# A change to a kernel

A Trainium2 kernel in Tile for eight cores. Each change is traced through the code before it is run; then its result is given, and at the end why.

## The inputs

From the reference program:

~~~python
kernel_name = 'mk_prb_d1_jaxref_r8_7cb9b8'
~~~

The reference program's inputs, by name, type and shape, before any split over the cores:

~~~text
L0_attn_x: bfloat16 [32, 256, 128]
L0_attn_nm_w1: bfloat16 [128, 128]
L0_attn_nm_b1: bfloat16 [128]
L0_attn_nm_w2: bfloat16 [128, 128]
L0_attn_nm_b2: bfloat16 [128]
L0_attn_q_w: bfloat16 [128, 128]
L0_attn_q_b: bfloat16 [128]
L0_attn_k_w: bfloat16 [128, 128]
L0_attn_k_b: bfloat16 [128]
L0_attn_v_w: bfloat16 [128, 128]
L0_attn_v_b: bfloat16 [128]
L0_ffn_gate_w: bfloat16 [16, 128]
L0_ffn_expert_bias: bfloat16 [16]
L0_ffn_w_gate: bfloat16 [16, 128, 128]
L0_ffn_w_up: bfloat16 [16, 128, 128]
L0_ffn_w_down: bfloat16 [16, 128, 128]
L0_ffn_shared_gate_w: bfloat16 [128, 128]
L0_ffn_shared_up_w: bfloat16 [128, 128]
L0_ffn_shared_down_w: bfloat16 [128, 128]
~~~

## The kernel

This version passes the check below.

~~~python
import concourse.bass as bass
import concourse.tile as tile
from concourse import mybir
from concourse.libnrt import PhysicalAddress
from concourse.replica_groups import get_dma_mask_from_physical, logical_to_physical_core_id
F32 = mybir.dt.float32
BF = mybir.dt.bfloat16
ALU = mybir.AluOpType
ACT = mybir.ActivationFunctionType
AX = mybir.AxisListType
ENG = mybir.EngineType
P = 128
D = 128
NE = 16
NT = 8
NC = 2
CT = 4
CH = 512
NEG = -1.0e30
EPS = 1e-5
ROUTE = 2.826
def input_shard_spec():
    return {"L0_attn_x": (("core_a", "core_b", "hbm"), None, None)}
def _full(t):
    return t[tuple(slice(None) for _ in t.shape)]
def _route(arm, src_rank, dst_rank):
    base = arm.logical - arm.logical % 8
    node = arm.pa.node_id
    src = logical_to_physical_core_id(base + src_rank, node)
    dst = logical_to_physical_core_id(base + dst_rank, node)
    pa = PhysicalAddress.from_phys(dst, node)
    return pa, get_dma_mask_from_physical(src, dst)
def kernel(tc: tile.TileContext, ins: dict, outs: list) -> None:
    nc = tc.nc
    out = outs[0]
    A = lambda n: _full(ins["L0_attn_" + n])
    Fn = lambda n: _full(ins["L0_ffn_" + n])
    from contextlib import ExitStack
    with ExitStack() as es:
        cst = es.enter_context(tc.tile_pool(name="cst", bufs=1))
        wk = es.enter_context(tc.tile_pool(name="wk", bufs=3))
        dr = es.enter_context(tc.tile_pool(name="dr", bufs=1, space=bass.MemoryType.DRAM))
        ps = es.enter_context(tc.tile_pool(name="ps", bufs=1, space=bass.MemoryType.PSUM))
        es.enter_context(tc.manual_schedule())
        def bank(tag, dt=F32, n=512, p=P):
            return ps.tile([p, n], dt, name="b" + tag, tag=tag, bufs=2)
        x_sb = cst.tile([P, NT, D], BF, name="x_sb")
        xd = A("x").flatten_outer_dims().rearrange("(t p) d -> p t d", t=NT)
        aw = cst.tile([P, 5, D], BF, name="aw")
        w1, w2, qw, kw, vw = [aw[:, i, :] for i in range(5)]
        gw_n = cst.tile([NE, D], BF, name="gw_n")
        brow = cst.tile([3, D], BF, name="brow")
        vrow = cst.tile([1, D + NE], BF, name="vrow")
        warm = cst.tile([1, 1], F32, name="warm")
        nc.vector.memset(warm[:], 1.0)
        nc.scalar.activation(out=warm[:], in_=warm[:], func=ACT.Sqrt)
        shw = cst.tile([P, 3, D], BF, name="shw")
        names = [("shared_gate_w", "w_gate"), ("shared_up_w", "w_up"), ("shared_down_w", "w_down")]
        wt = [cst.tile([P, NE, D], BF, name=f"wt{k}") for k in range(3)]
        def wdma(k, q):
            src = Fn(names[k][1])[8 * q:8 * q + 8].rearrange("e i d -> (e i) d")
            dst = wt[k][:, 8 * q:8 + 8 * q, :].rearrange("p e i -> p (e i)").unsqueeze(1)
            nc.sync.dma_start_transpose(out=dst, in_=src)
        for t in (0, 2):
            nc.sync.dma_start(out=x_sb[:, t:t + 2, :], in_=xd[:, t:t + 2, :])
        nc.sync.dma_start(out=x_sb[:, 4:8, :], in_=xd[:, 4:8, :])
        nc.scalar.dma_start(out=qw, in_=A("q_w")[:, :])
        nc.scalar.dma_start(out=kw, in_=A("k_w")[:, :])
        nc.scalar.dma_start(out=vw, in_=A("v_w")[:, :])
        nc.scalar.dma_start(out=vrow[:, 0:D], in_=A("v_b").unsqueeze(0))
        nc.sync.dma_start(out=w1, in_=A("nm_w1")[:, :])
        for k in range(2):
            nc.sync.dma_start(out=shw[:, k, :], in_=Fn(names[k][0])[:, :])
        wdma(0, 0)
        wdma(1, 0)
        nc.sync.dma_start(out=shw[:, 2, :], in_=Fn(names[2][0])[:, :])
        wdma(2, 0)
        xm = cst.tile([P, CT, 2 * D], BF, name="xm")
        nc.sync.dma_start(out=xm[:], in_=A("x").flatten_outer_dims().rearrange("(b p j) d -> p b (j d)", b=CT, j=2))
        for k in range(3):
            wdma(k, 1)
        idf = cst.tile([P, P], F32, name="idf")
        nc.vector.memset(idf[:], 0.0)
        mhalf = cst.tile([P, CT], F32, name="mhalf")
        nc.gpsimd.memset(mhalf[:], -0.5)
        eps_t = cst.tile([P, 1], F32, name="eps_t")
        nc.gpsimd.memset(eps_t[:], EPS)
        wz = cst.tile([P, CH], BF, name="wz")
        nc.vector.memset(wz[:], 0.0)
        ones2 = cst.tile([P, P], BF, name="ones2")
        nc.gpsimd.memset(ones2[:], 1.0)
        ones = cst.tile([1, P], BF, name="ones")
        nc.gpsimd.memset(ones[:], 1.0)
        nc.gpsimd.affine_select(out=idf[:], in_=idf[:], compare_op=ALU.not_equal, fill=1.0,
                                base=0, pattern=[[-1, P]], channel_multiplier=1)
        idb = cst.tile([P, P], BF, name="idb")
        nc.vector.tensor_copy(out=idb[:], in_=idf[:])
        nc.gpsimd.dma_start(out=w2, in_=A("nm_w2")[:, :])
        for i, n in enumerate(["nm_b1", "nm_b2", "q_b"]):
            nc.gpsimd.dma_start(out=brow[i:i + 1, :], in_=A(n).unsqueeze(0))
        nc.gpsimd.dma_start(out=gw_n[:], in_=Fn("gate_w")[:, :])
        nc.gpsimd.dma_start(out=vrow[:, D:D + NE], in_=Fn("expert_bias").unsqueeze(0))
        KW = 160
        masks = []
        for s in range(2):
            mk = cst.tile([P, KW], F32, name=f"mask{s}")
            nc.vector.memset(mk[:], 0.0)
            masks.append(mk)
        KS = 352
        pz = cst.tile([P, 3 * 512 + 2 * KS], BF, name="pz")
        pz5 = pz[:, 0:4 * 512].rearrange("p (b k) -> p b k", b=4)
        nc.vector.memset(pz5[:, :, KW:KS], 0.0)
        def pzt(t):
            return pz[:, t * 256:(t + 1) * 256]
        wb = bank("y")
        def spin(k, n=CH):
            for _ in range(k):
                nc.tensor.matmul(wb[:, 0:n], lhsT=wz[:, 0:P], rhs=wz[:, 0:n], start=True, stop=True, skip_group_check=True)
        xh = cst.tile([P, NC, CH], BF, name="xh")
        xl = cst.tile([P, NC, CH], BF, name="xl")
        xb = cst.tile([P, CT, 2 * D], F32, name="xb")
        ebias = cst.tile([P, NE], F32, name="ebias")
        ct_dr = dr.tile([NC, NE, CH], BF, name="ct_dr")
        cb = [cst.tile([P, NE, CH], BF, name=f"cb{c}") for c in range(NC)]
        scale = 1.0 / float(D) ** 0.5
        S = [dict() for _ in range(NC)]
        def tl(c, shape, dt, name):
            t = cst.tile(shape, dt, name=f"{name}{c}")
            S[c][name] = t
            return t
        wts = cst.tile([P, 3, D], BF, name="wts")
        st = cst.tile([P, NT, 6], F32, name="st")
        mv = cst.tile([P, NT, 2], F32, name="mv")
        sd = cst.tile([P, NT], F32, name="sd")
        rs = cst.tile([P, NT], F32, name="rs")
        xn = cst.tile([P, NT, D], F32, name="xn")
        def stats(t0, t1):
            for t in range(t0, t1):
                nc.vector.bn_stats(out=st[:, t, :], in_=x_sb[:, t, :])
                if t > t0:
                    nc.vector.bn_aggr(out=mv[:, t - 1, :], in_=st[:, t - 1, :])
            nc.vector.bn_aggr(out=mv[:, t1 - 1, :], in_=st[:, t1 - 1, :])
        nm = cst.tile([P, NT], F32, name="nm")
        def xnorm_pool(t):
            nc.gpsimd.tensor_scalar(out=xn[:, t, :], in0=x_sb[:, t, :], scalar1=nm[:, t:t + 1],
                                    scalar2=rs[:, t:t + 1], op0=ALU.add, op1=ALU.mult)
        def xnorm(t, eng):
            eng.tensor_scalar(out=xn[:, t, :], in0=x_sb[:, t, :], scalar1=mv[:, t, 0:1],
                              scalar2=rs[:, t:t + 1], op0=ALU.subtract, op1=ALU.mult)
        def trans(c):
            tp = bank("g")
            for t in range(CT):
                nc.tensor.transpose(tp[:, t * P:(t + 1) * P], xn[:, c * CT + t, :], idf[:])
            nc.scalar.copy(out=xh[:, c, :], in_=tp[:])
            return tp
        def low(c, tp):
            nc.vector.tensor_tensor(out=xl[:, c, :], in0=tp[:], in1=xh[:, c, :], op=ALU.subtract)
        def hid_hi(c):
            hp = bank("p")
            nc.tensor.matmul(hp[:], lhsT=w1, rhs=xh[:, c, :], start=True, stop=False)
            return hp
        def hid_lo(c, hp):
            nc.tensor.matmul(hp[:], lhsT=w1, rhs=xl[:, c, :], start=False, stop=True)
            hT = tl(c, [P, CH], BF, "hT")
            nc.scalar.activation(out=hT[:], in_=hp[:], func=ACT.Relu, bias=bcf[:, 0:1])
        def gate_mm(c, tag):
            gp = bank(tag)
            for t in range(CT):
                sl = slice(t * P, (t + 1) * P)
                o = gp[:, t * NE:(t + 1) * NE]
                nc.tensor.matmul(o, lhsT=xh[:, c, sl], rhs=gwt[:], start=(t == 0), stop=False, skip_group_check=True)
                nc.tensor.matmul(o, lhsT=xl[:, c, sl], rhs=gwt[:], start=False, stop=True, skip_group_check=True)
            sg = tl(c, [P, CT, NE], F32, "sg")
            nc.scalar.activation(out=sg[:].rearrange("p t e -> p (t e)"), in_=gp[:, 0:CT * NE], func=ACT.Tanh, scale=0.5)
        def gate_sel(c):
            sg = S[c]["sg"]
            eng = nc.vector if c == 0 else nc.gpsimd
            eng.tensor_scalar(out=sg[:], in0=sg[:], scalar1=0.5, scalar2=0.5, op0=ALU.mult, op1=ALU.add)
            yield
            sel = tl(c, [P, CT, NE], F32, "sel")
            eng.tensor_tensor(out=sel[:], in0=sg[:], in1=ebias[:].unsqueeze(1).to_broadcast([P, CT, NE]), op=ALU.add)
            yield
            m8 = tl(c, [P, CT, 8], F32, "m8")
            rep = tl(c, [P, CT, NE], F32, "rep")
            for t in range(CT):
                nc.vector.max(out=m8[:, t, :], in_=sel[:, t, :])
            for t in range(CT):
                nc.vector.match_replace(out=rep[:, t, :], in_to_replace=m8[:, t, :], in_values=sel[:, t, :], imm_value=-3.0e38)
            yield
            nc.vector.scalar_tensor_tensor(out=rep[:], in0=rep[:], scalar=-2.9e38, in1=sg[:], op0=ALU.is_lt, op1=ALU.mult)
            yield
            sm = tl(c, [P, CT], F32, "sm")
            nc.vector.tensor_reduce(out=sm[:], in_=rep[:], axis=AX.X, op=ALU.add)
            yield
            nc.vector.reciprocal(out=sm[:], in_=sm[:])
            yield
            cw = tl(c, [P, CT, NE], BF, "cw")
            nc.vector.scalar_tensor_tensor(out=cw[:], in0=rep[:], scalar=ROUTE,
                                           in1=sm[:].unsqueeze(2).to_broadcast([P, CT, NE]), op0=ALU.mult, op1=ALU.mult)
            yield
            tb = bank("y", BF, 1024)
            for t in range(CT):
                nc.tensor.transpose(tb[0:NE, t * P:(t + 1) * P], cw[:, t, :], idb[:])
            if c == 0:
                nc.tensor.transpose(tb[:, 4 * P:5 * P], shw[:, 2, :], idb[:])
            yield
            ctt = tl(c, [NE, CH], BF, "ctt")
            nc.vector.tensor_copy(out=ctt[:], in_=tb[0:NE, 0:CH])
            if c == 0:
                nc.scalar.copy(out=wts[:, 2, :], in_=tb[:, 4 * P:5 * P])
            (nc.gpsimd if c == 0 else nc.sync).dma_start(out=ct_dr[c], in_=ctt[:])
            near = 6 if c == 0 else 0
            for e in range(near):
                nc.sync.dma_start(out=cb[c][:, e, :], in_=ctt[e:e + 1, :].unsqueeze(1).broadcast_to([1, P, CH]))
            for a, b in ((6, 9), (9, 12), (12, 16)) if c == 0 else ((0, 4), (4, 8), (8, 12), (12, 16)):
                nc.sync.dma_start(out=cb[c][:, a:b, :], in_=ct_dr[c][a:b].unsqueeze(0).broadcast_to([P, b - a, CH]))
            yield
        def step(g, n=1):
            for _ in range(n):
                next(g, None)
        def query(c):
            hT = S[c]["hT"]
            qp = bank("p")
            nc.tensor.matmul(qp[:], lhsT=a_hi[:], rhs=hT[:], start=True, stop=False)
            nc.tensor.matmul(qp[:], lhsT=a_lo[:], rhs=hT[:], start=False, stop=True)
            qT = tl(c, [P, CH], BF, "qT")
            nc.scalar.activation(out=qT[:], in_=qp[:], func=ACT.Identity, bias=cq[:])
        def value(c):
            hT = S[c]["hT"]
            vp = bank("p")
            for t in range(CT):
                nc.tensor.matmul(vp[:, t * P:(t + 1) * P], lhsT=hT[:, t * P:(t + 1) * P], rhs=wv[:],
                                 start=(t == 0), stop=True, skip_group_check=True)
            v = S[c]["v"]
            nc.scalar.copy(out=v[:, :, 0:D], in_=vp[:].rearrange("p (t d) -> p t d", t=CT))
        def score_mm(c, b, tag):
            hT, qT = S[c]["hT"], S[c]["qT"]
            sp = bank(tag)
            for s in range(2):
                t = 2 * b + s
                k0 = b * 256 + (96 if s else 0)
                nc.tensor.matmul(sp[:, s * KW:(s + 1) * KW], lhsT=qT[:, t * P:(t + 1) * P], rhs=hT[:, k0:k0 + KW],
                                 start=(s == 0), stop=True, skip_group_check=True)
            return sp
        def score_max(c, b, sp):
            mx = S[c]["mx"]
            for s in range(2):
                t = 2 * b + s
                junk = wk.tile([P, KW], F32, name="junk", bufs=2)
                nc.vector.tensor_tensor_reduce(out=junk[:], in0=sp[:, s * KW:(s + 1) * KW], in1=masks[s][:], scale=1.0,
                                               scalar=-3.0e38, op0=ALU.add, op1=ALU.max, accum_out=mx[:, t:t + 1])
        def score_diag(c, b):
            for t in (2 * b, 2 * b + 1):
                nc.gpsimd.tensor_scalar(out=S[c]["dg"][:, t, :], in0=idb[:], scalar1=S[c]["mx"][:, t:t + 1], scalar2=-1.0,
                                        op0=ALU.mult, op1=ALU.mult)
        def score_T(c, b, tag):
            hT, qT, dg = S[c]["hT"], S[c]["qT"], S[c]["dg"]
            sp = bank(tag)
            for k in range(2):
                o = sp[:, k * KW:(k + 1) * KW]
                q0 = b * 256 + (96 if k else 0)
                key = (2 * b + k) * P
                nc.tensor.matmul(o, lhsT=hT[:, key:key + P], rhs=qT[:, q0:q0 + KW], start=(k == 0), stop=False, skip_group_check=True)
                nc.tensor.matmul(o, lhsT=idb[:], rhs=mb[k][:], start=False, stop=False, skip_group_check=True)
                nc.tensor.matmul(o, lhsT=ones2[:], rhs=dg[:].rearrange("p t q -> p (t q)")[:, q0:q0 + KW],
                                 start=False, stop=True, skip_group_check=True)
            S[c][f"sT{b}"] = sp
        def soft_exp(c, b):
            o = (2 * c + b) * 512
            dst = pz[:, o:o + 2 * KS].rearrange("p (s k) -> p s k", s=2)[:, :, 0:KW]
            nc.scalar.activation(out=dst, in_=S[c][f"sT{b}"][:, 0:2 * KW].rearrange("p (s k) -> p s k", s=2), func=ACT.Exp, scale=scale)
        def attend(c, b):
            pv = bank("p")
            for t in range(2):
                for k in range(2):
                    nc.tensor.matmul(pv[:, t * (D + 1):(t + 1) * (D + 1)], lhsT=pzt(c * CT + 2 * b + k)[:, t::2], rhs=S[c]["v"][:, 2 * b + k, :],
                                     start=(t == 0 and k == 0), stop=(k == 1), skip_group_check=True)
            rv = cst.tile([P, 2], F32, name=f"rv{c}{b}")
            pw = pv[:, 0:2 * (D + 1)].rearrange("p (t d) -> p t d", t=2)
            nc.vector.reciprocal(out=rv[:], in_=pw[:, :, D])
            for t in range(2):
                o = xb[:, 2 * c + b, t * D:(t + 1) * D]
                nc.vector.scalar_tensor_tensor(out=o, in0=pw[:, t, 0:D], scalar=rv[:, t:t + 1], in1=o, op0=ALU.mult, op1=ALU.add)
        for c in range(NC):
            tl(c, [P, CT], F32, "mx")
            tl(c, [P, CT, P], BF, "dg")
            v = tl(c, [P, CT, D + 1], BF, "v")
        PIECES = [(0, 0, 4), (1, 0, 2), (1, 2, 2)]
        NP = len(PIECES)
        recv = [cst.tile([P, 8, n * D], BF, name=f"recv{m}") for m, (_, _, n) in enumerate(PIECES)]
        res = [cst.tile([P, n // 2, 2 * D], BF, name=f"res{m}") for m, (_, _, n) in enumerate(PIECES)]
        od = _full(out).flatten_outer_dims().rearrange("(r t) d -> r t d", r=8)
        cc = None
        def open_cc():
            nonlocal cc
            cc = es.enter_context(tc.collective(replica_groups=[list(range(8))], shared_outs=[r_[:] for r_ in recv], sems=NP + 1))
        yc = [None] * NP
        blocks = [(0, [0], (0, 0, 4)), (1, [0], (1, 0, 4))]
        for m, (c, ft, n) in enumerate(PIECES):
            per = CT // n
            for i in range(NE // per):
                ge = list(range(1 + per * i, 1 + per * (i + 1)))
                split = m == NP - 1 and ge[-1] == NE
                blocks += [(m, [e], PIECES[m]) for e in ge] if split else [(m, ge, PIECES[m])]
        NB = len(blocks)
        H = [None] * NB
        XC = [None] * NB
        BOTH = (21, 25, 31, 33)
        POOLED = [b for b in range(13, NB) if b == 13 or b % 2 == 0 or b in BOTH or b >= NB - 4]
        EVAC = [2, 3, 4, 5, 6] + [b for b in range(9, NB) if b != 12 and (b not in POOLED or b in BOTH)]
        def scale_in(b):
            m, ge, (c, ft, n) = blocks[b]
            N, W = n * P, len(ge) * n * P
            tok = slice(ft * P, ft * P + N)
            xc = wk.tile([P, CH], BF, name="xc", bufs=6)
            nc.gpsimd.tensor_tensor(out=xc[:, 0:W].rearrange("p (e t) -> p e t", t=N),
                                    in0=xh[:, c, tok].unsqueeze(1).to_broadcast([P, len(ge), N]),
                                    in1=cb[c][:, ge[0] - 1:ge[-1], tok], op=ALU.mult)
            XC[b] = xc
        UB = [None] * NB
        UP = [None] * NB
        def proj(b, k, o):
            m, ge, (c, ft, n) = blocks[b]
            N = n * P
            tok = slice(ft * P, ft * P + N)
            for i, e in enumerate(ge):
                src = XC[b][:, i * N:(i + 1) * N] if k == 1 and b in POOLED else xh[:, c, tok]
                nc.tensor.matmul(o[:, i * N:(i + 1) * N], lhsT=wt[k][:, e - 1, :] if e else wts[:, k, :], rhs=src,
                                 start=(i == 0), stop=True, skip_group_check=True)
        GP = [None] * NB
        def gate_proj(b):
            GP[b] = bank("g")
            proj(b, 0, GP[b])
        def up_mm(b, tag):
            UP[b] = bank(tag)
            proj(b, 1, UP[b])
        def gu(b, late=False):
            m, ge, (c, ft, n) = blocks[b]
            N, W = n * P, len(ge) * n * P
            tok = slice(ft * P, ft * P + N)
            if GP[b] is None:
                gate_proj(b)
            gp = GP[b]
            if UP[b] is None:
                up_mm(b, "u" if b % 2 == 0 or b < 13 else "p")
            up = UP[b]
            s = wk.tile([P, CH], BF, name="s", bufs=4)
            nc.scalar.activation(out=s[:, 0:W], in_=gp[:, 0:W], func=ACT.Silu)
            UB[b] = (s, up, W)
            if not late:
                uev(b)
        def uev(b):
            s, up, W = UB[b]
            if b in EVAC:
                u_ = wk.tile([P, CH], BF, name="ub", bufs=4)
                nc.scalar.copy(out=u_[:, 0:W], in_=up[:, 0:W])
                UB[b] = (s, u_, W)
        def hm(b, eng=nc.vector):
            s, u_, W = UB[b]
            if b == 1:
                h = cst.tile([P, CH], BF, name="hs")
            else:
                h = wk.tile([P, CH], BF, name="h", bufs=12)
            eng.tensor_tensor(out=h[:, 0:W], in0=s[:, 0:W], in1=u_[:, 0:W], op=ALU.mult)
            H[b] = h
        def resid(b):
            nc.gpsimd.tensor_tensor(out=xb[:, b, :], in0=xm[:, b, :], in1=bv[:], op=ALU.add)
        def combine(b, eng=nc.vector):
            m, ge, (c, ft, n) = blocks[b]
            if ge[0] == 0 or b in POOLED:
                return
            N, W = n * P, len(ge) * n * P
            h2 = wk.tile([P, CH], BF, name="h2", bufs=8)
            eng.tensor_tensor(out=h2[:, 0:W].rearrange("p (e t) -> p e t", t=N), in0=H[b][:, 0:W].rearrange("p (e t) -> p e t", t=N),
                              in1=cb[c][:, ge[0] - 1:ge[-1], ft * P:ft * P + N], op=ALU.mult)
            H[b] = h2
        def y_bank(m):
            if yc[m] is None:
                yc[m] = bank("y")
                return True
            return False
        def down(b):
            m, ge, (c, ft, n) = blocks[b]
            N = n * P
            if b == 1:
                return
            if b > 1 and m > 0 and yc[m] is None:
                y_bank(m)
                for t in range(n):
                    o = ((PIECES[m][1] + t) // 2) * 2 * P + t % 2
                    nc.tensor.matmul(yc[m][:, t * D:(t + 1) * D], lhsT=H[1][:, o:o + 2 * P - 1:2], rhs=wts[:, 2, :],
                                     start=(t == 0), stop=False, skip_group_check=True)
            first = y_bank(m)
            for i, e in enumerate(ge):
                for t in range(n):
                    o = i * N + (t // 2) * 2 * P + t % 2
                    nc.tensor.matmul(yc[m][:, t * D:(t + 1) * D], lhsT=H[b][:, o:o + 2 * P - 1:2], rhs=wt[2][:, e - 1, :] if e else wts[:, 2, :],
                                     start=(first and i == 0 and t == 0), stop=(e == NE), skip_group_check=True)
            if ge[-1] == NE:
                finish(m)
        def finish(m):
            c, ft, n = PIECES[m]
            N = n * P
            nb, b0 = n // 2, (c * CT + ft) // 2
            nc.vector.tensor_tensor(out=res[m][:], in0=yc[m][:, 0:n * D].rearrange("p (b e) -> p b e", b=nb),
                                    in1=xb[:, b0:b0 + nb, :], op=ALU.add)
            base = (c * CT + ft) * P
            groups = [(cc.sems[m], 1, 8)] if m < NP - 1 else [(cc.sems[m], 1, 5), (cc.sems[m + 1], 5, 8)]
            for arm in tc.SwitchCoreId(engines=[ENG.Pool, ENG.SP], n=128):
                r = arm.logical % 8
                if r == 0:
                    if m == 0:
                        cc.wait_entry_barrier(synchronizes=[r_[:] for r_ in recv])
                    for g, (sem, r0, r1) in enumerate(groups):
                        tot = sum(_route(arm, q, 0)[1].bit_count() for q in range(r0, r1))
                        cc.wait_inc(sem, tot, acquire=[recv[m][:, r0:r1, :]])
                        if g == 0:
                            nc.sync.dma_start(out=od[0, base:base + N].rearrange("(b p j) d -> p b (j d)", p=P, j=2), in_=res[m][:])
                        for b in range(nb):
                            for q0, q1 in ((1, 4), (4, 8)) if m < NP - 1 else ((r0, r1),):
                                nc.sync.dma_start(out=od[q0:q1, base + b * 256:base + (b + 1) * 256].rearrange("q (p j) d -> p q (j d)", j=2),
                                                  in_=recv[m][:, q0:q1, b * 2 * D:(b + 1) * 2 * D])
                else:
                    pa, mask = _route(arm, r, 0)
                    sem = [sm for sm, r0, r1 in groups if r0 <= r < r1][0]
                    cc.remote_dma(recv[m][:, r, :], res[m][:].rearrange("p b e -> p (b e)"), remote_sem=sem,
                                  pid=pa.pnc, routing_id=pa.rid, dma_engine_mask=mask)
        spin(7)
        t0 = bank("g", BF, 1024)
        nc.tensor.transpose(t0[:, 0:P], w2, idb[:])
        stats(0, 2)
        stats(2, 4)
        nc.gpsimd.tensor_scalar(out=nm[:, 0:CT], in0=mv[:, 0:CT, 0], scalar1=-1.0, scalar2=0.0, op0=ALU.mult, op1=ALU.add)
        nc.scalar.activation(out=sd[:, 0:CT], in_=mv[:, 0:CT, 1], func=ACT.Sqrt, bias=eps_t[:])
        nc.scalar.activation(out=warm[:], in_=warm[:], func=ACT.Silu)
        w2t = cst.tile([P, P], BF, name="w2t")
        nc.vector.tensor_copy(out=w2t[:], in_=t0[:, 0:P])
        spin(1)
        t1 = bank("g")
        nc.tensor.matmul(t1[:, 0:128], lhsT=qw, rhs=w2t[:], start=True, stop=True, skip_group_check=True)
        nc.tensor.matmul(t1[:, 128:256], lhsT=kw, rhs=w2t[:], start=False, stop=True, skip_group_check=True)
        nc.vector.reciprocal(out=rs[:, 0:CT], in_=sd[:, 0:CT])
        xnorm_pool(3)
        for t in (0, 1, 2):
            xnorm(t, nc.vector)
        t9 = bank("p", BF, 1024)
        nc.tensor.transpose(t9[:, 0:3], brow[:], idb[0:3, 0:3])
        nc.tensor.transpose(t9[:, 4:4 + NE], gw_n[:], idb[0:NE, 0:NE])
        bcf = cst.tile([P, 3], F32, name="bcf")
        nc.vector.tensor_copy(out=bcf[:], in_=t9[:, 0:3])
        bcol = cst.tile([P, 3], BF, name="bcol")
        nc.vector.tensor_copy(out=bcol[:], in_=t9[:, 0:3])
        gwt = cst.tile([P, NE], BF, name="gwt")
        nc.vector.tensor_copy(out=gwt[:], in_=t9[:, 4:4 + NE])
        tp0 = trans(0)
        t3 = bank("y")
        nc.tensor.matmul(t3[:, 128:256], lhsT=w2t[:], rhs=vw, start=True, stop=True, skip_group_check=True)
        nc.tensor.matmul(t3[:, 0:1], lhsT=qw, rhs=bcol[:, 1:2], start=False, stop=True, skip_group_check=True)
        t6 = bank("u", BF, 1024)
        for k in range(2):
            nc.tensor.transpose(t6[:, k * P:(k + 1) * P], shw[:, k, :], idb[:])
        b2r = cst.tile([P, P], BF, name="b2r")
        nc.gpsimd.tensor_copy(out=b2r[:], in_=bcol[:, 1:2].to_broadcast([P, P]))
        for s, mk in enumerate(masks):
            off = 32 * s
            nc.gpsimd.affine_select(out=mk[:], in_=mk[:], compare_op=ALU.is_ge, fill=NEG,
                                    base=32 - off, pattern=[[1, KW]], channel_multiplier=-1)
            nc.gpsimd.affine_select(out=mk[:], in_=mk[:], compare_op=ALU.is_ge, fill=NEG,
                                    base=32 + off, pattern=[[-1, KW]], channel_multiplier=1)
        mb = [cst.tile([P, KW], BF, name=f"mb{k}") for k in range(2)]
        for k in range(2):
            nc.gpsimd.tensor_copy(out=mb[k][:], in_=masks[k][:])
        for c in range(NC):
            nc.gpsimd.memset(S[c]["v"][:, :, D:D + 1], 1.0)
        wqk = cst.tile([P, 256], F32, name="wqk")
        nc.scalar.copy(out=wqk[:], in_=t1[:, 0:256])
        stats(4, 6)
        nc.vector.tensor_copy(out=wts[:, 0:2, :].rearrange("p k d -> p (k d)"), in_=t6[:, 0:2 * P])
        spin(1)
        hp0 = hid_hi(0)
        low(0, tp0)
        stats(6, 8)
        bq = cst.tile([P, 1], F32, name="bq")
        nc.vector.tensor_tensor(out=bq[:], in0=t3[:, 0:1], in1=bcf[:, 2:3], op=ALU.add)
        nc.vector.tensor_scalar(out=nm[:, CT:NT], in0=mv[:, CT:NT, 0], scalar1=-1.0, scalar2=None, op0=ALU.mult)
        nc.gpsimd.tensor_scalar(out=rs[:, CT:NT], in0=mv[:, CT:NT, 1], scalar1=EPS, scalar2=None, op0=ALU.add)
        nc.gpsimd.tensor_tensor(out=rs[:, CT:NT], in0=rs[:, CT:NT], in1=mhalf[:], op=ALU.pow)
        xnorm_pool(7)
        xnorm_pool(6)
        gu(0)
        hid_lo(0, hp0)
        gate_mm(0, "y")
        t2 = bank("p")
        nc.tensor.matmul(t2[:, 0:128], lhsT=wqk[:, 0:128], rhs=wqk[:, 128:256], start=True, stop=True, skip_group_check=True)
        nc.tensor.matmul(t2[:, 128:129], lhsT=wqk[:, 128:256], rhs=bq[:], start=False, stop=True, skip_group_check=True)
        gu(2)
        t4 = bank("p")
        nc.tensor.matmul(t4[:, 0:128], lhsT=b2r[:], rhs=vw, start=True, stop=False, skip_group_check=True)
        nc.tensor.matmul(t4[:, 0:128 + NE], lhsT=ones[:], rhs=vrow[:], start=False, stop=True, skip_group_check=True)
        g0, g1 = gate_sel(0), gate_sel(1)
        a_hi = cst.tile([P, P], BF, name="a_hi")
        nc.vector.tensor_copy(out=a_hi[:], in_=t2[:, 0:128])
        a_lo = cst.tile([P, P], BF, name="a_lo")
        nc.vector.tensor_tensor(out=a_lo[:], in0=t2[:, 0:128], in1=a_hi[:], op=ALU.subtract)
        cq = cst.tile([P, 1], F32, name="cq")
        nc.vector.tensor_copy(out=cq[:], in_=t2[:, 128:129])
        nc.vector.tensor_copy(out=ebias[:], in_=t4[:, 128:128 + NE])
        step(g0, 2)
        for t in (4, 5):
            xnorm(t, nc.vector)
        step(g0, 1)
        hm(0)
        bv = cst.tile([P, 2 * D], F32, name="bv")
        nc.vector.tensor_copy(out=bv[:, 0:D], in_=t4[:, 0:128])
        wv = cst.tile([P, P], BF, name="wv")
        nc.vector.tensor_copy(out=wv[:], in_=t3[:, 128:256])
        query(0)
        gu(3, late=True)
        tp1 = trans(1)
        uev(3)
        hm(2, nc.gpsimd)
        step(g0, 4)
        hp1 = hid_hi(1)
        low(1, tp1)
        gu(1)
        sp0 = score_mm(0, 0, "p")
        hid_lo(1, hp1)
        score_max(0, 0, sp0)
        score_diag(0, 0)
        step(g0, 1)
        gate_mm(1, "y")
        step(g0, 1)
        hm(3)
        gu(4)
        hm(1)
        query(1)
        sp1 = score_mm(0, 1, "p")
        score_max(0, 1, sp1)
        step(g1, 2)
        score_diag(0, 1)
        gu(5)
        hm(4)
        gu(6)
        sp0 = score_mm(1, 0, "p")
        sp1 = score_mm(1, 1, "p")
        score_T(0, 0, "y")
        score_max(1, 0, sp0)
        score_diag(1, 0)
        score_max(1, 1, sp1)
        score_diag(1, 1)
        hm(5)
        score_T(0, 1, "y")
        for b in (7, 8):
            gate_proj(b)
            up_mm(b, "u")
        score_T(1, 0, "p")
        score_T(1, 1, "p")
        nc.gpsimd.tensor_copy(out=bv[:, D:2 * D], in_=bv[:, 0:D])
        nc.scalar.activation(out=warm[:], in_=warm[:], func=ACT.Exp)
        for c in range(NC):
            for b in range(2):
                soft_exp(c, b)
        open_cc()
        gu(7)
        gu(8)
        down(0)
        hm(6)
        combine(2)
        combine(3)
        resid(2)
        resid(3)
        combine(4, nc.gpsimd)
        combine(6, nc.gpsimd)
        resid(0)
        resid(1)
        down(2)
        down(3)
        step(g1, 1)
        combine(5)
        up_mm(9, "p")
        up_mm(10, "p")
        down(5)
        down(4)
        step(g1, 4)
        scale_in(13)
        gu(9)
        hm(7)
        combine(7)
        down(6)
        gu(10)
        hm(8)
        step(g1, 2)
        combine(8)
        gu(11)
        hm(9)
        extra = {
            12: [lambda: value(0)],
            14: [lambda: attend(0, 0)],
            16: [lambda: attend(0, 1)],
            18: [lambda: value(1)],
            21: [lambda: attend(1, 0)],
            24: [lambda: attend(1, 1)],
        }
        c_at, d_at, x_at, h_at = {}, {}, {}, {}
        for b in range(NB):
            pooled = b in POOLED
            if b >= 10:
                h_at.setdefault(max(b, 10), []).append(b)
            ct_ = b + (0 if pooled else 1)
            if b < 7:
                continue
            if b > 8:
                c_at.setdefault(max(ct_, 10), []).append(b)
            lag = 4 if b == NB - 5 else 3 if b < NB - 2 else 1
            d_at.setdefault(max(ct_ + lag, max(d_at, default=0)), []).append(b)
            if pooled and b > 13:
                x_at.setdefault(max(b - 4, 10), []).append(b)
        for i in range(10, NB + 6):
            for b in x_at.get(i, []):
                scale_in(b)
            if 11 < i < NB:
                gu(i)
            for f in extra.get(i, []):
                f()
            for b in h_at.get(i, []):
                hm(b)
            for b in c_at.get(i, []):
                combine(b)
            for b in d_at.get(i, []):
                down(b)
~~~

## The check

Each version is built for the chip and then run in the instruction-level simulator with its race detector on. The run must end, and the outputs must be finite and agree with the reference within bounds. A version can fail by a data race, a semaphore race, a deadlock, NaN or inf, wrong values, a read of memory that it has not written, or a refusal by the build. The simulator fills memory that was never written with NaN and refuses most reads of bytes that still belong to an earlier tile. Tile gives a tile its slot at its first write; tiles of one tag take their slots in the order in which the code first writes them, while other ready work may be reordered; a deadlock over slots is found when the kernel is built.

## Change 1, to the kernel above

~~~diff
--- before.py
+++ after.py
@@ -505,33 +505,34 @@
         cq = cst.tile([P, 1], F32, name="cq")
         nc.vector.tensor_copy(out=cq[:], in_=t2[:, 128:129])
         nc.vector.tensor_copy(out=ebias[:], in_=t4[:, 128:128 + NE])
+        bv = cst.tile([P, 2 * D], F32, name="bv")
+        nc.vector.tensor_copy(out=bv[:, 0:D], in_=t4[:, 0:128])
         step(g0, 2)
         for t in (4, 5):
             xnorm(t, nc.vector)
         step(g0, 1)
         hm(0)
-        bv = cst.tile([P, 2 * D], F32, name="bv")
-        nc.vector.tensor_copy(out=bv[:, 0:D], in_=t4[:, 0:128])
-        wv = cst.tile([P, P], BF, name="wv")
-        nc.vector.tensor_copy(out=wv[:], in_=t3[:, 128:256])
+        step(g0, 1)
         query(0)
         gu(3, late=True)
         tp1 = trans(1)
         uev(3)
         hm(2, nc.gpsimd)
-        step(g0, 4)
         hp1 = hid_hi(1)
         low(1, tp1)
+        step(g0, 3)
+        wv = cst.tile([P, P], BF, name="wv")
+        nc.vector.tensor_copy(out=wv[:], in_=t3[:, 128:256])
         gu(1)
         sp0 = score_mm(0, 0, "p")
         hid_lo(1, hp1)
         score_max(0, 0, sp0)
         score_diag(0, 0)
-        step(g0, 1)
         gate_mm(1, "y")
         step(g0, 1)
         hm(3)
         gu(4)
+        step(g0, 1)
         hm(1)
         query(1)
         sp1 = score_mm(0, 1, "p")
~~~

### Trace

1. The diff, hunk by hunk (there is one).
 - The `bv` tile and its copy from `t4[:, 0:128]` (PSUM tag "p") move up, to just after the `ebias` copy.
 - `step(g0, 1)` is added before `query(0)`. `wv`, read from `t3[:, 128:256]` (tag "y"), leaves that place.
 - `step(g0, 4)` before `hid_hi(1)` goes. `step(g0, 3)` and then `wv` come after `low(1, tp1)`.
 - `step(g0, 1)` before `gate_mm(1, "y")` goes. A `step(g0, 1)` is added after `gu(4)`.

2. Generator count. `gate_sel` segments: 1 affine, 2 `sel`, 3 max/match_replace, 4 is_lt, 5 reduce, 6 reciprocal, 7 `cw`, 8 `tb` transposes, 9 `ctt`, `wts` and DMAs. The old calls 2+1+4+1+1 give 9. The new calls are 2 (1-2), 1 (3), 1 (4), 3 (5-7), 1 (8), 1 (9), again 9. Segment 8 now falls at the call after `gate_mm(1, "y")`, and segment 9 after `gu(4)`. No segment is lost or doubled.

3. Tag "y", two slots. The old first writes run `wb`, `t3`, gate 0, `tb0`, gate 1, `score_T(0,0)`, `score_T(0,1)`. The new order swaps `tb0` and gate 1. With slots A and B: `wb` A, `t3` B, gate 0 A, gate 1 B, `tb0` A, `score_T(0,0)` B, `score_T(0,1)` A, and the later order is unchanged. Does gate 1 wait for a `t3` release written behind it? `t3` is read by `bq` and by `nc.vector.tensor_copy(out=wv[:], in_=t3[:, 128:256])`, both written before `gate_mm(1, "y")`. No "y" tile is first written between the old and new places of `wv`, so holding B longer blocks nothing.

4. Can the wait on `wv` close a cycle through VectorE's queue? In front of `wv` stand `low(1, tp1)` and segments 5-7. `low` needs the transposes of `trans(1)` and the ScalarE `xh` copy. Segments 5-7 need only `rep` and the in-order chain before them. None needs gate 1, `tb0` or a matmul written after `gate_mm(1)`. That wait ends.

5. `tb0` in slot A needs gate 0 released: its reader is the Tanh in `gate_mm(0, "y")`, long before. It also needs `cw` (segment 7) and `shw[:, 2, :]`, a load near the top. `score_T(0,0)` takes B after gate 1's Tanh. `score_T(0,1)` takes A after `ctt` and the `wts[:, 2, :]` copy, both in segment 9 and written before it.

6. Do stale written-bits matter after the swap? Gate 1 uses `start=(t == 0)`, which clears the whole bank over four quadrants, so columns at t=1..3 overwrite with their first matmul and add with their second. `score_T` also starts with `k == 0`. The Trainium skill's PSUM page says a 2-byte transpose overwrites and never accumulates; `tb0` has unit steps and even runs, so its elements land in place.

7. Tag "p". The order `t2`, `t4`, query 0, `hp1`, `sp0`, `hp1`'s successor query 1 is unchanged. `hp1` takes `t4`'s slot; the readers `ebias` and `bv` are now both earlier. Query 0 takes `t2`'s slot after `a_hi`, `a_lo` and `cq`, which precede.

8. Segments 8 and 9 against `gu(4)`. On TensorE, `tb0` comes before `gu(4)`'s matmuls. Gate bank 4 takes `tp1`'s slot, released by `low(1)` and the `xh` copy. Up bank 4 takes block 3's "u" slot, released by `uev(3)`. Block 5 needs block 1's up bank, released by `hm(1)`, which now sits behind `ctt`; `ctt` needs only `tb0`. ScalarE meets the `wts` copy after `gu(4)`'s Silu and evacuation, and `tb0` does not depend on them.

9. Work pools: the `hm` order 0, 2, 3, 1, 4 is kept, as is the `gu` order, so the "s", "ub" and "h" tags are first written in the same order as before. `hm(3)` now runs before `ctt` and reads only block 3's tiles.

10. First readers of the moved writes: `wv` in `value(0)` at loop trip 12; `bv` in the Pool copy and `resid`; `wts[:, 2, :]` in `down(0)`; `cb[0]` in `combine(2)`. All lie after segment 9 in the code. The `ct_dr[0]` write on Pool precedes its sync reads in code, and Tile tracks that tile, so the loads wait on the completion semaphore.

11. No new operand, tile or size appears. The riskiest change is gate 1 taking `t3`'s bank; the `wv` copy ahead of it on VectorE closes that. The forecast is a pass.

Verdict before the run: it passes the check (chance of passing: 93 in 100).

### Result

The version passed the check.

## Why change 1 passed

A near version deadlocked:

~~~text
concourse.bass_interp.DeadlockException: Deadlock detected!
Tile bp_384 (needed by I-385, InstMatmult from kernel.py::242) is waiting for a slot of tag 'p' of pool 'ps' (bufs=2); all of that tag's slots are held by bp_319, bp_368.
If the tiles on a line above must be live at the same time, raise bufs= for their tag or give some of them another tag.
Core 0, ins I-386, InstMatmult from kernel.py::242 deadlocked waiting for instruction I-385, InstMatmult from kernel.py::242 to start in instruction I-386
Core 0, ins I-387, InstMatmult from kernel.py::163 deadlocked waiting for instruction I-386, InstMatmult from kernel.py::242 to start in instruction I-387
[cut]
~~~

From that version to this one:

~~~diff
--- before.py
+++ after.py
@@ -506,4 +506,6 @@
         nc.vector.tensor_copy(out=cq[:], in_=t2[:, 128:129])
         nc.vector.tensor_copy(out=ebias[:], in_=t4[:, 128:128 + NE])
+        bv = cst.tile([P, 2 * D], F32, name="bv")
+        nc.vector.tensor_copy(out=bv[:, 0:D], in_=t4[:, 0:128])
         step(g0, 2)
         for t in (4, 5):
@@ -529,6 +531,4 @@
         gate_mm(1, "y")
         step(g0, 1)
-        bv = cst.tile([P, 2 * D], F32, name="bv")
-        nc.vector.tensor_copy(out=bv[:, 0:D], in_=t4[:, 0:128])
         hm(3)
         gu(4)
~~~

The place most easily broken is tag `p`, which has two banks. `t4` gives its bank back only after its readers, the `ebias` copy and `nc.vector.tensor_copy(out=bv[:, 0:D], in_=t4[:, 0:128])`. This version writes both before `query(0)`, so nothing later on VectorE stands in front of them.

The near version put the `bv` copy after `gate_mm(1, "y")` and a `step(g0, 1)`. The message says `bp_384` waits while `bp_319` and `bp_368` hold both slots. These are `sp0`, `t4` and `hp1`: line 242 of the printed kernel, which I-385 and I-386 share, is the matmul of `score_mm`, and line 163, that of I-387 behind them, is the matmul of `hid_lo`.

The cycle then closes on both slots. `hp1` is freed only after `hid_lo` and its ScalarE read, and that matmul is behind `sp0` on TensorE. `t4` is freed only by the `bv` copy, which is behind `score_max(0, 0, sp0)` on VectorE, and that reads `sp0`.

The deciding rule is in the message and the code: a slot frees after the tile's last access, and a reader queued behind work that needs a slot of the tag never runs if no other slot of that tag can come free. The kernel's `tc.manual_schedule()` keeps VectorE's instructions in the written order. The build finds this, so no program reaches a chip.

The trace in hindsight. Step 7 decided it: both readers of `t4` precede `hp1`. It never takes `sp0` through its wait, though that is where the near version stuck. Two phrases there are off. "`hp1` takes `t4`'s slot" is a guess: the near message shows `hp1` and `t4` holding both slots together. "now both earlier" is false as a change: in the kernel before change 1 the `bv` copy already stood before `query(0)`.

Steps 3, 5 and 11 likewise assume a fixed rotation of tag `y`; gate 1 may take gate 0's bank instead, freed earlier. The `wv` copy precedes it either way. Step 8 assumes the same of tags `g` and `u`, and its "now sits behind `ctt`" is no change: in the kernel before change 1, segment 9 already stood before `hm(1)`. The counts in steps 2 and 9 hold: nine segments, and the `hm` order 0, 2, 3, 1, 4. The pass settles the slot doubts for the build and the simulator only.

To carry over. When a copy out of a two-slot PSUM tag moves, check for every later tile of that tag that the copy is not queued on its engine behind a reader of that tile, while the other slot's release sits behind that tile's own matmul.
